# A change to a kernel

A Trainium2 kernel in Tile for eight cores. Each change is traced through the code before it is run; then its result is given, and at the end why.

## The inputs

From the reference program:

~~~python
kernel_name = 'mk_seq_preln_d1_jaxref_r8_e00280'
~~~

The reference program's inputs, by name, type and shape, before any split over the cores:

~~~text
L0_attn_x: bfloat16 [4, 1024, 128]
L0_attn_w_qkv: bfloat16 [128, 384]
L0_attn_b_qkv: bfloat16 [384]
L0_attn_w_out: bfloat16 [128, 128]
L0_attn_b_out: bfloat16 [128]
L0_attn_w1_rpe: bfloat16 [1, 32]
L0_attn_b1_rpe: bfloat16 [32]
L0_attn_w2_rpe: bfloat16 [32, 16]
L0_attn_b2_rpe: bfloat16 [16]
L0_ffn_router_w: bfloat16 [8, 128]
L0_ffn_w_gate: bfloat16 [8, 128, 256]
L0_ffn_w_up: bfloat16 [8, 128, 256]
L0_ffn_w_down: bfloat16 [8, 256, 128]
~~~

## The kernel

This version passes the check below. Parts that the changes do not touch are left out, as marked.

~~~python
import contextlib
import numpy as np
import concourse.bass as bass
from concourse import mybir
F32 = mybir.dt.float32
BF16 = mybir.dt.bfloat16
U32 = mybir.dt.uint32
ACT = mybir.ActivationFunctionType
ALU = mybir.AluOpType
ET = mybir.EngineType
H = 16
COPY01 = (5, 6, 7)
ON_POOL01 = ()
ON_POOL23 = ()
KEPT = 4
LMAX = float(np.log1p(1023.0))
POOL_UNITS = (16, 26, 29, 33, 35, 48, 50, 52, 54, 56)
POOL_AV = (19, 29, 33, 36, 38, 52, 54, 56, 58, 60)
TR = 896
NW = 640
def input_shard_spec():
    return {}
def _bf16(a):
    import ml_dtypes
    return np.asarray(a, np.float32).astype(ml_dtypes.bfloat16)
def _consts(nc):
    def grp(off):
        r = np.concatenate([np.arange(NW) + off, np.arange(NW) + 512 + off]).astype(np.float32)
        rel = (np.sign(r) * np.log1p(np.abs(r))).astype(np.float32)
        return np.repeat(rel.reshape(2, 1, NW), 32, axis=1).reshape(64, NW)
# ... lines 31 to 36 left out
    pack = np.concatenate(
        [np.eye(128, dtype=np.float32), hm, np.tile(np.arange(8, dtype=np.float32), (128, 1))], axis=1
# ... lines 39 to 47 left out
def _rep(ap, n):
    return bass.AP(ap.tensor, ap.offset, [[0, n]] + [list(d) for d in ap.ap])
def kernel(tc, ins, outs):
# ... lines 51 to 55 left out
    fr_d = nc.dram_tensor("fr", [16, 2048], F32)
    eg_d = [nc.dram_tensor("eg0", [32, NW], BF16), nc.dram_tensor("eg1", [32, NW], BF16)]
    with contextlib.ExitStack() as es:
        cst = es.enter_context(tc.tile_pool(name="cst", bufs=1))
        wk = es.enter_context(tc.tile_pool(name="wk", bufs=3))
        pp = es.enter_context(tc.tile_pool(name="pp", bufs=16))
        pq = es.enter_context(tc.tile_pool(name="pq", bufs=4))
        ps = es.enter_context(tc.tile_pool(name="ps", bufs=3, space=bass.MemoryType.PSUM))
        pm = es.enter_context(tc.tile_pool(name="pm", bufs=1, space=bass.MemoryType.PSUM))
        po = es.enter_context(tc.tile_pool(name="po", bufs=1, space=bass.MemoryType.PSUM))
        mano = es.enter_context(contextlib.ExitStack())
        mano.enter_context(tc.manual_schedule(engines={ET.DVE, ET.Pool, ET.SP}))
        def psS(dtype=F32):
            return ps.tile([128, 1024 if dtype == F32 else 2048], dtype, tag="S", name="S")
        def psM(dtype=F32):
            return pm.tile([128, 512 if dtype == F32 else 1024], dtype, tag="M", name="M")
        def ct(shape, dtype, name):
            return cst.tile(shape, dtype, name=name)
# ... lines 74 to 82 left out
        def load_x(row, n0, n1):
            nc.sync.dma_start(
                out=xt[:, n0:n1, :],
                in_=xf[bass.ds(row, 128 * (n1 - n0)), :].rearrange("(n p) c -> p n c", p=128),
            )
# ... lines 88 to 140 left out
        def rpe_weights():
            for c in range(4):
                s = slice(32 * c, 32 * c + 32)
                nc.vector.tensor_copy(out=w2b[s, c % 2, :], in_=w2c[s, :])
            nc.vector.tensor_copy(out=b2f[:], in_=b2c[:])
            nc.gpsimd.tensor_copy(out=w2h[:], in_=w2b[:])
# ... lines 147 to 149 left out
        def bias_hid(reg, rel):
            s = slice(64 * reg, 64 * reg + 64)
            nc.scalar.activation(out=hid[s, :], in_=rel, func=ACT.Relu, scale=w1f[s, :], bias=b1f[s, :])
        def bias_hid1():
            s = slice(64, 128)
            nc.gpsimd.tensor_scalar(
                out=hid[s, :], in0=relt[s, :], scalar1=w1f[s, :], scalar2=b1f[s, :], op0=ALU.mult, op1=ALU.add
            )
            nc.gpsimd.tensor_scalar(out=hid[s, :], in0=hid[s, :], scalar1=0.0, scalar2=None, op0=ALU.max)
        def bias_mm0(f, a, b):
            for c in range(a, b):
                nc.tensor.matmul(
                    out=f[0:32, 128 * c : 128 * c + 128],
                    lhsT=w2b[0:64].rearrange("p a b -> p (a b)"),
                    rhs=hid[0:64, 128 * c : 128 * c + 128],
                    start=True,
                    stop=True,
                )
        hhi = ct([128, NW], BF16, "hhi")
        hlo = ct([128, NW], BF16, "hlo")
        def bias_split():
            s = slice(64, 128)
            nc.gpsimd.tensor_copy(out=hhi[s, :], in_=hid[s, :])
            nc.gpsimd.tensor_tensor(out=hlo[s, :], in0=hid[s, :], in1=hhi[s, :], op=ALU.subtract)
        def bias_mm_split(a, b):
            s = slice(64, 128)
            f = psM()
            for i, hh in enumerate((hhi, hlo)):
                nc.tensor.matmul(
                    out=f[0:32, 0 : b - a],
                    lhsT=w2h[s].rearrange("p a b -> p (a b)"),
                    rhs=hh[s, a:b],
                    start=(i == 0),
                    stop=(i == 1),
                )
            return f
        def bias_exp(reg, f, a=0, b=NW):
            nc.scalar.activation(out=egs[reg][:, a:b], in_=f[0:32, 0 : b - a], func=ACT.Exp, bias=b2f[:])
        def bias_out(reg):
            (nc.sync, nc.scalar)[reg].dma_start(out=eg_d[reg][:, :], in_=egs[reg][:])
        def table(reg, c0, c1, h0=0, h1=H):
            g = c0 // 512
            src = eg_d[reg][16 * g + h0 : 16 * g + h1, c0 - 512 * g : c1 - 512 * g]
            src = bass.AP(src.tensor, src.offset, [[1, 128]] + [list(d) for d in src.ap])
            nc.sync.dma_start(out=tab[reg][:, h0:h1, c0:c1], in_=src)
# ... lines 195 to 200 left out
        def ln_st(a, b):
            for n in range(a, b):
                nc.vector.bn_stats(out=st[:, n, :], in_=xt[:, n, :])
        def ln_mv(a, b):
            for n in range(a, b):
                nc.vector.bn_aggr(out=mv[:, n, :], in_=st[:, n, :])
        def ln_bn(a, b):
            ln_st(a, b)
            ln_mv(a, b)
        def ln_rstd(a, b):
            nc.vector.tensor_scalar(
                out=ve[:, a:b], in0=mv[:, a:b, 1], scalar1=1e-5, scalar2=None, op0=ALU.add
            )
            nc.gpsimd.tensor_tensor(out=rstd[:, a:b], in0=ve[:, a:b], in1=nhalf[:, a:b], op=ALU.pow)
        def ln_apply(a, b, eng=None):
            for n in range(a, b):
                (eng or nc.vector).tensor_scalar(
                    out=xn[:, n, :],
                    in0=xt[:, n, :],
                    scalar1=mv[:, n, 0:1],
                    scalar2=rstd[:, n : n + 1],
                    op0=ALU.subtract,
                    op1=ALU.mult,
                )
        def ln_transpose(a, b):
            tp = psM(BF16)
            for n in range(a, b):
                nc.tensor.transpose(out=tp[:, 128 * (n - a) : 128 * (n - a) + 128], in_=xn[:, n, :], identity=identj)
            return tp
        KT = ct([128, 1024], BF16, "KT")
# ... lines 231 to 234 left out
        def mm_k(ps_, a, b):
            nc.tensor.matmul(out=ps_, lhsT=wqkv[:, 128:256], rhs=xnT[:, 128 * a : 128 * b], start=True, stop=True)
        def mm_q(ps_, a, b):
            nc.tensor.matmul(out=ps_, lhsT=wqkv[:, 0:128], rhs=xnT[:, 128 * a : 128 * b], start=True, stop=True)
        def mm_v(ps_, a, b):
            for n in range(a, b):
                nc.tensor.matmul(
                    out=ps_[:, 128 * (n - a) : 128 * (n - a) + 128],
                    lhsT=xnT[:, 128 * n : 128 * n + 128],
                    rhs=wqkv[:, 256:384],
                    start=True,
                    stop=True,
                )
        def ev_q(ps_, a, b):
            n = b - a
            if a:
                nc.vector.tensor_scalar(
                    out=qT[:, 128 * a : 128 * b].rearrange("p (n c) -> p n c", n=n),
                    in0=ps_.rearrange("p (n c) -> p n c", n=n)[:, :, ::-1],
                    scalar1=bf[:],
                    scalar2=None,
                    op0=ALU.add,
                )
                return
            nc.scalar.activation(
                out=qT[:, 128 * a : 128 * b].rearrange("p (n c) -> p n c", n=n),
                in_=ps_.rearrange("p (n c) -> p n c", n=n)[:, :, ::-1],
                func=ACT.Identity,
                bias=bf[:],
            )
        def ev_v(ps_, a, b):
            nc.vector.tensor_copy(
                out=vaug[:, a:b, :, 0:8].rearrange("p n h d -> p (n h) d"),
                in_=ps_.rearrange("p (m d) -> p m d", d=8),
            )
        def heads_mask(o):
            h = slice(8 * o, 8 * o + 8)
            src = hcol[:, h].rearrange("p (h c) -> p h c", c=1).to_broadcast([128, 8, 128])
            nc.scalar.copy(out=hm01[:, h, :], in_=src)
        def q_mask(o, qt, eng=None):
            h = slice(8 * o, 8 * o + 8)
            q = qT[:, 128 * qt : 128 * qt + 128].rearrange("p (o c) -> p o c", o=1)
            (eng or nc.vector).tensor_tensor(
                out=qexp[:, h, qt, :], in0=q.to_broadcast([128, 8, 128]), in1=hm01[:, h, :], op=ALU.mult
            )
        O_tiles = {}
        gens, head01, gsb = [], [], []
        pend_mul, pend_av, pend_pool = [], [], []
        def kb_of(kp_, k):
            return (3, 7)[kp_ // 2] - 2 * (kp_ % 2) - k
        def unit_qk(qt, kp_, k, o):
            S = psS()
            kb = kb_of(kp_, k)
            for i in range(2):
                nc.tensor.matmul(
                    out=S[:, 512 * i : 512 * i + 512],
                    lhsT=KT[:, 128 * kb : 128 * kb + 128],
                    rhs=qexp[:, 8 * o + 4 * i : 8 * o + 4 * i + 4, qt, :],
                    start=True,
                    stop=True,
                )
            return S
        def unit_exp(qt, kp_, k, o, S):
            P = pp.tile([128, 8, 128], BF16, tag="P", name="P")
            nc.scalar.activation(out=P[:], in_=S[:], func=ACT.Exp, scale=float(1.0 / np.sqrt(8.0)))
            pend_mul.append(((qt, kp_, k, o), P))
        def do_mul(pool=False):
            key, P = pend_mul.pop(-1 if pool else 0)
            qt, kp_, k, o = key
            c0 = 128 * (qt + 2 * (kp_ % 2) + k)
            (nc.gpsimd if pool else nc.vector).tensor_tensor(
                out=P[:], in0=P[:], in1=tab[kp_ // 2][:, 8 * o : 8 * o + 8, c0 : c0 + 128], op=ALU.mult
            )
            (pend_pool if pool else pend_av).append((key, P))
        av_count = {}
        def do_av(pend=None):
            (qt, kp_, k, o), P2 = (pend or pend_av).pop(0)
            if qt not in O_tiles:
                O_tiles[qt] = po.tile([128, H, 9], F32, tag="O", name="O")
                av_count[qt] = 0
            O = O_tiles[qt]
            for hh in range(8):
                h = 8 * o + hh
                nc.tensor.matmul(
                    out=O[:, h, :],
                    lhsT=P2[:, hh, :],
                    rhs=vaug[:, kb_of(kp_, k), h, :],
                    start=(av_count[qt] == 0 and hh == 0),
                    stop=(av_count[qt] >= 14),
                    skip_group_check=True,
                )
            av_count[qt] += 1
            if av_count[qt] == 16:
                norm(O_tiles.pop(qt), onp[:, qt, :].rearrange("p (h d) -> p h d", h=H))
                if qt % 2:
                    gens.append(head(qt - 1, onp[:, qt - 1 : qt + 1, :], xtb[:, qt - 1 : qt + 1, :], qt == 3))
                    if qt == 1:
                        head01.append(gens[-1])
        onp = ct([128, 4, 128], BF16, "onp")
        x2s = ct([128, 4, 128], F32, "x2s")
        x2h = ct([128, 4, 2, 128], BF16, "x2h")
        xTb = ct([128, 4, 128], BF16, "xTb")
        xg = ct([128, 8, 4, 128], BF16, "xg")
        def norm(O, on):
            rec = wk.tile([128, H], F32, name="rec")
            nc.vector.reciprocal(out=rec[:], in_=O[:, :, 8])
            nc.vector.tensor_tensor(
                out=on,
                in0=O[:, :, 0:8],
                in1=rec[:].rearrange("p (h o) -> p h o", o=1).to_broadcast([128, H, 8]),
                op=ALU.mult,
            )
        def head(q, on, xres, last):
            cp = nc.scalar.copy if last else nc.vector.tensor_copy
            two = lambda ap: ap.rearrange("p (n c) -> p n c", n=2)
            t1 = psM(BF16)
            for j in range(2):
                nc.tensor.transpose(out=t1[:, 128 * j : 128 * j + 128], in_=on[:, j, :], identity=identb)
            yield
            onT = wk.tile([128, 256], BF16, name="onT")
            cp(out=onT[:], in_=t1[:, 0:256])
            yp = psM()
            for j in range(2):
                o_ = yp[:, 128 * j : 128 * j + 128]
                nc.tensor.matmul(out=o_, lhsT=onT[:, 128 * j : 128 * j + 128], rhs=wout[:], start=True, stop=True)
            yield
            x2 = x2s[:, q : q + 2, :]
            nc.vector.tensor_tensor(out=x2, in0=two(yp[:, 0:256]), in1=xres, op=ALU.add)
            st2 = wk.tile([128, 2, 6], F32, name="st2")
            mv2 = wk.tile([128, 2, 2], F32, name="mv2")
            for j in range(2):
                nc.vector.bn_stats(out=st2[:, j, :], in_=x2s[:, q + j, :])
                nc.vector.bn_aggr(out=mv2[:, j, :], in_=st2[:, j, :])
            rs2 = wk.tile([128, 2], F32, name="rs2")
            ve2 = wk.tile([128, 2], F32, name="ve2")
            nc.vector.tensor_scalar(out=ve2[:], in0=mv2[:, :, 1], scalar1=1e-5, scalar2=None, op0=ALU.add)
            nc.gpsimd.tensor_tensor(out=rs2[:], in0=ve2[:], in1=nhalf[:, 0:2], op=ALU.pow)
            yield
            xn2 = wk.tile([128, 2, 128], F32, name="xn2")
            t2 = psM()
            for j in range(2):
                nc.vector.tensor_scalar(
                    out=xn2[:, j, :],
                    in0=x2s[:, q + j, :],
                    scalar1=mv2[:, j, 0:1],
                    scalar2=rs2[:, j : j + 1],
                    op0=ALU.subtract,
                    op1=ALU.mult,
                )
                nc.tensor.transpose(out=t2[:, 128 * j : 128 * j + 128], in_=xn2[:, j, :], identity=identf)
            yield
            xTf = wk.tile([128, 256], F32, name="xTf")
            cp(out=xTf[:], in_=t2[:, 0:256])
            if last:
                nc.vector.tensor_copy(out=xTb[:, q : q + 2, :], in_=two(t2[:, 0:256]))
            else:
                nc.gpsimd.tensor_copy(out=xTb[:, q : q + 2, :], in_=two(xTf[:]))
            lp = psM()
            for j in range(2):
                nc.tensor.matmul(
                    out=lp[:, 8 * j : 8 * j + 8],
                    lhsT=pairs(xTf[:], j) if last else xTf[:, 128 * j : 128 * j + 128],
                    rhs=rwf[:],
                    start=True,
                    stop=True,
                )
            yield
            lg = lp
            if not last:
                lg = wk.tile([128, 16], F32, name="lg")
                nc.vector.tensor_copy(out=lg[:], in_=lp[:, 0:16])
            mx = wk.tile([128, 2, 8], F32, name="mx")
            ix = wk.tile([128, 2, 8], U32, name="ix")
            for j in range(2):
                nc.vector.max(out=mx[:, j, :], in_=lg[:, 8 * j : 8 * j + 8])
            for j in range(2):
                nc.vector.max_index(out=ix[:, j, :], in_max=mx[:, j, :], in_values=lg[:, 8 * j : 8 * j + 8])
            ex = wk.tile([128, 2, 2], F32, name="ex")
            nc.gpsimd.tensor_tensor(out=ex[:], in0=inve[:], in1=mx[:, :, 0:2], op=ALU.pow)
            ixf = wk.tile([128, 2, 2], F32, name="ixf")
            nc.vector.tensor_copy(out=ixf[:], in_=ix[:, :, 0:2])
            e0 = wk.tile([128, 2, 2, 8], F32, name="e0")
            nc.vector.tensor_tensor(
                out=e0[:].rearrange("p n k e -> p (n k) e"),
                in0=iota8.rearrange("p (o e) -> p o e", o=1).to_broadcast([128, 4, 8]),
                in1=ixf[:].rearrange("p n (k o) -> p (n k) o", o=1).to_broadcast([128, 4, 8]),
                op=ALU.is_equal,
            )
            yield 0
            sg = wk.tile([128, 2, 2], F32, name="sg")
            sm = wk.tile([128, 2, 1], F32, name="sm")
            nc.vector.tensor_scalar(out=sg[:], in0=ex[:], scalar1=1.0, scalar2=None, op0=ALU.add)
            nc.vector.reciprocal(out=sg[:], in_=sg[:])
            nc.vector.scalar_tensor_tensor(
                out=sm[:], in0=sg[:, :, 0:1], scalar=1e-10, in1=sg[:, :, 1:2], op0=ALU.add, op1=ALU.add
            )
            nc.vector.reciprocal(out=sm[:], in_=sm[:])
            nc.vector.tensor_tensor(out=sg[:], in0=sg[:], in1=sm[:].to_broadcast([128, 2, 2]), op=ALU.mult)
            nc.vector.tensor_tensor(
                out=e0[:].rearrange("p n k e -> p (n k) e"),
                in0=e0[:].rearrange("p n k e -> p (n k) e"),
                in1=sg[:].rearrange("p n (k o) -> p (n k) o", o=1).to_broadcast([128, 4, 8]),
                op=ALU.mult,
            )
            ge = wk.tile([128, 2, 8], F32 if last else BF16, name="ge32" if last else "ge")
            nc.vector.tensor_tensor(out=ge[:], in0=e0[:, :, 0, :], in1=e0[:, :, 1, :], op=ALU.add)
            if last:
                gsb.append(ge)
                yield 1
            def gates(gb, half_, j):
                for i in range(4):
                    nc.tensor.matmul(
                        out=gb[:, 128 * i : 128 * i + 128],
                        lhsT=ge[:, j, 4 * half_ + i : 4 * half_ + i + 1].to_broadcast([128, 128]),
                        rhs=identb,
                        start=True,
                        stop=True,
                    )
            def gated(gb, half_, j, via=False):
                if via:
                    gs = wk.tile([128, 512], BF16, name="gsb")
                    nc.scalar.copy(out=gs[:], in_=gb[:, 0:512])
                    gb = gs
                nc.vector.tensor_tensor(
                    out=xg[:, 4 * half_ : 4 * half_ + 4, q + j, :],
                    in0=gb[:, 0:512].rearrange("p (e t) -> p e t", e=4),
                    in1=xTb[:, q + j : q + j + 1, :].to_broadcast([128, 4, 128]),
                    op=ALU.mult,
                )
            def residual():
                nc.gpsimd.tensor_copy(out=x2h[:, q : q + 2, 0, :], in_=x2s[:, q : q + 2, :])
                nc.gpsimd.tensor_tensor(
                    out=x2h[:, q : q + 2, 1, :],
                    in0=x2s[:, q : q + 2, :],
                    in1=x2h[:, q : q + 2, 0, :],
                    op=ALU.subtract,
                )
            if last:
                residual()
                return
            for half_ in range(2):
                for j in range(2):
                    gb = psM()
                    gates(gb, half_, j)
                    yield
                    gated(gb, half_, j)
            residual()
        def pairs(ap, b):
            return ap.rearrange("p (m b) -> p b m", b=2)[:, b, :]
        u01 = ct([128, KEPT, 512], BF16, "u01")
        def up(out, q, e):
            for k in range(2):
                nc.tensor.matmul(
                    out=out[:, 256 * k : 256 * k + 256],
                    lhsT=wu[:, e, 128 * k : 128 * k + 128],
                    rhs=xg[:, e, q : q + 2, :].rearrange("p n t -> p (n t)"),
                    start=True,
                    stop=True,
                )
        def ups(q=0):
            for e in range(KEPT):
                ub = psM()
                up(ub, q, e)
                yield
                nc.vector.tensor_copy(out=u01[:, e, :], in_=ub[:])
        def silus(q, i):
            g = psS()
            for jj in range(4):
                nc.tensor.matmul(
                    out=g[:, 256 * jj : 256 * jj + 256],
                    lhsT=wg[:, 2 * i + jj // 2, 128 * (jj % 2) : 128 * (jj % 2) + 128],
                    rhs=xTb[:, q : q + 2, :].rearrange("p n t -> p (n t)"),
                    start=True,
                    stop=True,
                )
            th = pp.tile([128, 2, 512], BF16, tag="P", name="th")
            nc.scalar.activation(out=th[:].rearrange("p a b -> p (a b)"), in_=g[:], func=ACT.Silu)
            return th
        def tail23(newY, gsb, copies):
            cnt = [0]
            def acc(lhsT, rhs, out_, last):
                nc.tensor.matmul(
                    out=out_, lhsT=lhsT, rhs=rhs, start=(cnt[0] == 0), stop=last, skip_group_check=True
                )
                cnt[0] += 1
            def residual_in():
                for j in range(2):
                    for hl in range(2):
                        w = identbj[:, (384, 256)[j] : (384, 256)[j] + 256]
                        for b in range(2):
                            acc(pairs(w, b), x2h[:, 2 + j, hl, :], Y[:, 128 * b : 128 * b + 128], False)
            pend = []
            def weigh():
                i, y_ = pend.pop(0)
                for c in range(2):
                    zs = pq.tile([128, 2, 128], BF16, tag="gsb%d" % c, name="zs")
                    e = 2 * i + c
                    eng = "aaaaaaav"[e]
                    yc = y_[:, 256 * c : 256 * c + 256].rearrange("p (b t) -> p b t", b=2)
                    if eng == "a":
                        for b in range(2):
                            nc.scalar.activation(
                                out=zs[:, b, :], in_=yc[:, b, :], func=ACT.Copy, scale=ge[:, b, e : e + 1]
                            )
                    else:
                        (nc.vector if eng == "v" else nc.gpsimd).tensor_tensor(
                            out=zs[:],
                            in0=yc,
                            in1=ge[:, :, e : e + 1].to_broadcast([128, 2, 128]),
                            op=ALU.mult,
                        )
                    acc(identb, zs[:].rearrange("p b t -> p (b t)"), Y[:, 0:256], e == 7)
            gth = {}
            gub = {}
            def g(i):
                gth[i] = silus(2, i)
            def u(i):
                gub[i] = psS()
                for c in range(2):
                    for k in range(2):
                        nc.tensor.matmul(
                            out=gub[i][:, 512 * c + 256 * k : 512 * c + 256 * k + 256],
                            lhsT=wu[:, 2 * i + c, 128 * k : 128 * k + 128],
                            rhs=xTb[:, 2:4, :].rearrange("p n t -> p (n t)"),
                            start=True,
                            stop=True,
                        )
            def m(i, yt):
                th, ub = gth[i], gub[i]
                for c in range(2):
                    uv = ub[:, 512 * c : 512 * c + 512]
                    e = 2 * i + c
                    if e in copies:
                        uc = pq.tile([128, 512], BF16, tag="uc", name="uc")
                        nc.scalar.copy(out=uc[:], in_=uv)
                        uv = uc[:]
                    eng = nc.gpsimd if e in ON_POOL23 else nc.vector
                    eng.tensor_tensor(out=th[:, c, :], in0=th[:, c, :], in1=uv, op=ALU.mult)
                    for b in range(2):
                        for k in range(2):
                            nc.tensor.matmul(
                                out=yt[:, 256 * c + 128 * b : 256 * c + 128 * b + 128],
                                lhsT=pairs(th[:, c, 256 * k : 256 * k + 256], b),
                                rhs=wd[:, e, k, :],
                                start=(k == 0),
                                stop=(k == 1),
                            )
                pend.append((i, yt))
            g(0)
            g(1)
            yield
            g(2)
            yield
            u(0)
            g(3)
            u(1)
            yield
            m(0, psM()[:])
            yield
            ge, Y = gsb[0], newY()
            u(2)
            residual_in()
            m(1, psS()[:, 0:512])
            u(3)
            weigh()
            m(2, psM()[:])
            weigh()
            m(3, psS()[:, 0:512])
            weigh()
            weigh()
            nc.scalar.copy(out=y23[:, 0:128], in_=Y[:, 0:128])
            nc.vector.tensor_copy(out=y23[:, 128:256], in_=Y[:, 128:256])
        def ffn(q, Y, yout, ths):
            cnt = [0]
            def acc(lhs, rhs, last):
                for b in range(2):
                    nc.tensor.matmul(
                        out=Y[:, 128 * b : 128 * b + 128],
                        lhsT=pairs(lhs, b),
                        rhs=rhs,
                        start=(cnt[0] == 0),
                        stop=last,
                        skip_group_check=True,
                    )
                    cnt[0] += 1
            for j in range(2):
                for hl in range(2):
                    acc(identbj[:, (384, 256)[j] : (384, 256)[j] + 256], x2h[:, q + j, hl, :], False)
            ubs = {}
            slot = [None]
            def ahead(n):
                for e in range(KEPT, 8):
                    if e in ubs or len(ubs) >= n:
                        continue
                    i = len(ubs)
                    if i % 2 == 0:
                        slot[0] = psS()
                    ubs[e] = slot[0][:, 512 * (i % 2) : 512 * (i % 2) + 512]
                    up(ubs[e], q, e)
            hTs = []
            for e in range(8):
                if e % 2 == 0:
                    hp = pp.tile([128, 2, 512], BF16, tag="P", name="hT")
                hT = hp[:, e % 2, :]
                if e == 0:
                    ahead(8)
                    for c in COPY01:
                        uc = pq.tile([128, 512], BF16, tag="uc", name="uc")
                        nc.scalar.copy(out=uc[:], in_=ubs[c])
                        ubs[c] = uc[:]
                u = ubs[e] if e in ubs else u01[:, e, :]
                eng = nc.gpsimd if e in ON_POOL01 else nc.vector
                eng.tensor_tensor(out=hT, in0=ths[e // 2][:, e % 2, :], in1=u, op=ALU.mult)
                hTs.append(hT)
                yield
                for i in ([e - 1] if e else []) + ([7] if e == 7 else []):
                    for k in range(2):
                        acc(hTs[i][:, 256 * k : 256 * k + 256], wd[:, i, k, :], i == 7 and k == 1)
            yield
            nc.scalar.copy(out=yout, in_=Y[:, 0:256])
        flag = ct([1, 1], U32, "flag")
        safe = ct([128, 4], F32, "safe")
        def guard():
            G = psM()
            for i in range(2):
                nc.gpsimd.tensor_copy(out=gmask[:, 16 * i : 16 * i + 16], in_=hmask)
            for i in range(2):
                w = wqkv[:, 128 * i : 128 * i + 128]
                nc.tensor.matmul(out=G[:, 128 * i : 128 * i + 128], lhsT=w, rhs=w, start=True, stop=True)
            hx = wk.tile([32, 2], F32, name="hx")
            aw2 = wk.tile([32, 16], F32, name="aw2")
            b2a = wk.tile([16, 1], F32, name="b2a")
            one = wk.tile([128, 1], F32, name="one")
            ba = wk.tile([128, 1], F32, name="ba")
            g_ = nc.gpsimd
            g_.memset(safe[:], 1.0)
            g_.memset(one[:], 1.0)
            def absv(out, in_):
                nc.vector.scalar_tensor_tensor(out=out, in0=in_, scalar=-1.0, in1=in_, op0=ALU.mult, op1=ALU.max)
            absv(hx[:, 0:1], w1f[0:32])
            absv(aw2[:], w2b[0:32, 0, :])
            absv(b2a[:], b2f[0:16])
            absv(ba[:], bf[:])
            g_.tensor_scalar(out=hx[:, 0:1], in0=hx[:, 0:1], scalar1=LMAX, scalar2=b1f[0:32], op0=ALU.mult, op1=ALU.add)
            g_.tensor_scalar(out=hx[:, 0:1], in0=hx[:, 0:1], scalar1=0.0, scalar2=None, op0=ALU.max)
            g_.tensor_scalar(out=safe[:, 3:4], in0=ba[:], scalar1=0.5, scalar2=None, op0=ALU.is_le)
            yield
            ga = wk.tile([128, 2, 128], F32, name="ga")
            nc.vector.tensor_tensor(
                out=ga[:].rearrange("p i (h d) -> p (i h) d", d=8),
                in0=G[:, 0:256].rearrange("p (m d) -> p m d", d=8),
                in1=gmask[:].rearrange("p (m o) -> p m o", o=1).to_broadcast([128, 32, 8]),
                op=ALU.mult,
            )
            yield
            gs = wk.tile([128, 2], F32, name="gs")
            nc.vector.tensor_reduce(
                out=gs[:], in_=ga[:], op=ALU.add, axis=mybir.AxisListType.X, apply_absolute_value=True
            )
            g_.tensor_scalar(out=safe[:, 0:2], in0=gs[:], scalar1=float(0.9 / np.sqrt(8.0)), scalar2=None, op0=ALU.is_le)
            F = psM()
            nc.tensor.matmul(out=F[0:16, 0:1], lhsT=aw2[:], rhs=hx[:, 0:1], start=True, stop=True)
            yield
            nc.vector.tensor_scalar(
                out=safe[0:16, 2:3], in0=F[0:16, 0:1], scalar1=b2a[:], scalar2=24.0, op0=ALU.add, op1=ALU.is_le
            )
            C = psM()
            nc.tensor.matmul(out=C[0:1, 0:4], lhsT=one[:], rhs=safe[:], start=True, stop=True)
            yield
            low = wk.tile([1, 4], F32, name="low")
            nc.vector.tensor_scalar(out=low[:], in0=C[0:1, 0:4], scalar1=127.5, scalar2=None, op0=ALU.is_lt)
            nc.vector.tensor_reduce(out=flag[:], in_=low[:], op=ALU.max, axis=mybir.AxisListType.X)
            yield
        def shifted():
            space = [(t[:].rearrange("p h c -> p (h c)")) for t in tab]
            used = [0, 0]
            def ct(shape, dtype, name):
                n = int(np.prod(shape[1:])) * (2 if dtype == F32 else 1)
                i = 0 if used[0] + n <= H * TR else 1
                ap = space[i][0 : shape[0], used[i] : used[i] + n]
                used[i] += n
                ap = ap.bitcast(F32) if dtype == F32 else ap
                return ap if len(shape) == 2 else ap.rearrange("p (a b) -> p a b", a=shape[1])
            relr = ct([32, 2048], F32, "relr")
            fr = ct([16, 2048], F32, "fr_s")
            nc.sync.dma_start(out=relr[:], in_=_rep(rels_d[0, :], 32))
            nc.scalar.activation(out=relr[:], in_=relr[:], func=ACT.Relu, scale=w1f[0:32, :], bias=b1f[0:32, :])
            for i in range(4):
                f = psM()
                c = slice(512 * i, 512 * i + 512)
                nc.tensor.matmul(out=f[0:16, :], lhsT=w2b[0:32, 0, :], rhs=relr[:, c], start=True, stop=True)
                nc.vector.tensor_scalar(out=fr[:, c], in0=f[0:16, :], scalar1=b2f[0:16], scalar2=None, op0=ALU.add)
            nc.sync.dma_start(out=fr_d[:, :], in_=fr[:])
            wf = ct([128, 384], F32, "wf")
            nc.vector.tensor_copy(out=wf[:], in_=wqkv[:])
            xr = ct([128, 1024], F32, "xr")
            kr = ct([128, 1024], F32, "kr")
            qf = ct([128, 1024], F32, "qf")
            xnf = ct([128, 128], F32, "xnf")
            tabh = ct([128, 1920], F32, "tabh")
            qh = ct([128, 128], F32, "qh")
            sb = ct([128, 1024], F32, "sb")
            mx = wk.tile([128, 8], F32, name="mxs")
            nmx = wk.tile([128, 1], F32, name="nmx")
            rc = wk.tile([128, 1], F32, name="rc")
            pb = ct([128, 1024], BF16, "pb")
            pT = ct([128, 1024], BF16, "pT")
            onall = ct([128, 8, 128], BF16, "onall")
            ong = ct([128, 4, 128], BF16, "ong")
            xres = ct([128, 4, 128], BF16, "xres")
            with tc.For_i(0, 4, 1) as b:
                nc.sync.dma_start(out=xt[:], in_=xf[bass.ds(b * 1024, 1024), :].rearrange("(n p) c -> p n c", p=128))
                ln_bn(0, 8)
                ln_rstd(0, 8)
                for n in range(8):
                    nc.vector.tensor_scalar(
                        out=xnf[:],
# ... lines 752 to 756 left out
                    )
                    tp = psM()
                    nc.tensor.transpose(out=tp[:, 0:128], in_=xnf[:], identity=identf)
                    nc.vector.tensor_copy(out=xr[:, 128 * (7 - n) : 128 * (8 - n)], in_=tp[:, 0:128][:, ::-1])
                for i in range(2):
# ... lines 762 to 770 left out
                    if i == 0:
                        nc.scalar.activation(out=qf[:], in_=qk[:][:, ::-1], func=ACT.Identity, bias=bf[:])
                    else:
                        nc.scalar.copy(out=kr[:], in_=qk[:])
                for n in range(8):
                    vp = psM()
                    nc.tensor.matmul(
                        out=vp[:, 0:128], lhsT=xr[:, 128 * n : 128 * n + 128], rhs=wf[:, 256:384], start=True, stop=True
                    )
                    ev_v(vp[:, 0:128], n, n + 1)
                for h in range(H):
                    src = fr_d[h : h + 1, :]
                    nc.sync.dma_start(out=tabh[:], in_=bass.AP(src.tensor, src.offset, [[1, 128], [1, 1920]]))
                    with tc.For_i(0, 8, 1) as qt:
# ... lines 785 to 791 left out
                        S = psS()
# ... lines 793 to 800 left out
                        nc.scalar.activation(out=pb[:], in_=sb[:], func=ACT.Exp, bias=nmx[:])
                        tp = psM(BF16)
                        for n in range(8):
                            c_ = slice(128 * n, 128 * n + 128)
                            nc.tensor.transpose(out=tp[:, c_], in_=pb[:, c_], identity=identb)
                        nc.vector.tensor_copy(out=pT[:], in_=tp[:])
                        O = po.tile([128, 16], F32, tag="O", name="Os")
# ... lines 808 to 823 left out
                with tc.For_i(0, 2, 1) as g:
# ... lines 825 to 833 left out
                    for q, y in ((0, y01), (2, y23)):
                        Y = po.tile([128, 256], F32, tag="O", name="Y")
# ... lines 836 to 843 left out
        with tc.manual_schedule(engines={ET.PE, ET.Activation}):
# ... lines 845 to 866 left out
            ln_rstd(2, 4)
            qa = psM()
            kv = po.tile([128, 512], F32, tag="O", name="kv")
            mm_q(qa[:, 0:128], 0, 1)
# ... lines 871 to 874 left out
            bias_mm0(f0, 0, 2)
            q_mask(0, 0)
            q_mask(1, 0)
            bias_hid1()
        u_order = [(0, 1, 1, 0), (0, 1, 1, 1), (0, 1, 0, 0), (0, 1, 0, 1)]
        u_order += [(0, 0, k, o) for k in (1, 0) for o in range(2)]
        for qt in range(4):
            for kp_ in range(4):
                for o in range(2):
                    for k in (0, 1):
                        if (qt, kp_, k, o) not in u_order:
                            u_order.append((qt, kp_, k, o))
        wg = ct([128, 8, 256], BF16, "wg")
        wu = ct([128, 8, 256], BF16, "wu")
        wd = ct([128, 8, 2, 128], BF16, "wd")
        brow = ct([1, 128], F32, "brow")
        brow2 = ct([1, 2, 128], BF16, "brow2")
        browb = ct([128, 128], F32, "browb")
        xtb = ct([128, 4, 128], F32, "xtb")
        def with_bias(out, in_):
            for n in range(4):
                nc.gpsimd.tensor_tensor(out=out[:, n, :], in0=in_[:, n, :], in1=browb[:], op=ALU.add)
        rwf = ct([128, 8], F32, "rwf")
        def prologue_rest():
            bias_mm0(f0, 2, 5)
            bias_exp(0, f0)
            bias_out(0)
            table(0, 256, 512, 0, 8)
            table(0, 256, 512, 8, 16)
            table(0, 0, 256, 0, 8)
            table(0, 0, 256, 8, 16)
            ln_apply(2, 4)
            tpb = ln_transpose(2, 4)
            ln_st(4, 8)
            nc.vector.tensor_copy(out=xnT[:, 256:512], in_=tpb[:, 0:256])
            ln_mv(4, 8)
            ln_rstd(4, 8)
            bias_split()
            kb_ = psM()
            mm_k(kb_[:, 0:256], 2, 4)
            nc.vector.tensor_copy(out=KT[:, 256:512], in_=kb_[:, 0:256])
            yield
            ev_v(kv[:, 256:512], 0, 2)
            yield
            ln_apply(4, 8)
            yield
            tpc = ln_transpose(4, 8)
            nc.vector.tensor_copy(out=xnT[:, 512:1024], in_=tpc[:, 0:512])
            kc = psM()
            mm_k(kc[:], 4, 8)
            for c in (256, 0):
                nc.vector.tensor_copy(out=KT[:, 512 + c : 768 + c], in_=kc[:, c : c + 256])
            yield
            vb = psM()
            mm_v(vb[:, 0:256], 2, 4)
            ev_v(vb[:, 0:256], 2, 4)
            f1 = bias_mm_split(0, 512)
            bias_exp(1, f1, 0, 512)
            f2 = bias_mm_split(512, NW)
            bias_exp(1, f2, 512, NW)
            bias_out(1)
            yield
            vc = psM()
            mm_v(vc[:], 4, 8)
            ev_v(vc[:], 4, 8)
            table(1, 0, 256)
            table(1, 256, 512)
            for r in range(2):
                table(r, 512, 640)
            nc.sync.dma_start(out=identbj[:, 256:640], in_=identb_d[:, 256:640])
            nc.sync.dma_start(out=wg[:], in_=ins["L0_ffn_w_gate"].rearrange("e d h -> d e h"))
            nc.sync.dma_start(out=wu[:], in_=ins["L0_ffn_w_up"].rearrange("e d h -> d e h"))
            nc.sync.dma_start(out=wd[:], in_=ins["L0_ffn_w_down"].rearrange("e (k p) d -> p e k d", p=128))
            for r in range(2):
                table(r, 640, 768)
            for r in range(2):
                table(r, 768, 896)
            yield
            qb = psM()
            mm_q(qb[:, 0:384], 1, 4)
            ev_q(qb[:, 0:384], 1, 4)
            q_mask(0, 1, nc.gpsimd)
            q_mask(1, 1, nc.gpsimd)
            yield
            yield
            br = psM()
            nc.tensor.matmul(out=br[0:1, 0:128], lhsT=bqk[:, 2:3], rhs=wout[:], start=True, stop=False)
            nc.tensor.matmul(out=br[0:1, 0:128], lhsT=ones1[:, 0:1], rhs=bout[:], start=False, stop=True)
            nc.vector.tensor_copy(out=brow[:], in_=br[0:1, 0:128])
            nc.vector.tensor_copy(out=brow2[:, 0, :], in_=brow[:])
            nc.vector.tensor_tensor(out=brow2[:, 1, :], in0=brow[:], in1=brow2[:, 0, :], op=ALU.subtract)
            yield
            br = psM()
            for j in range(2):
                nc.tensor.matmul(out=br[:, 0:128], lhsT=ones1[:], rhs=brow2[:, j, :], start=(j == 0), stop=(j == 1))
            nc.vector.tensor_copy(out=browb[:], in_=br[:, 0:128])
            with_bias(xtb, xt[:, 0:4, :])
            nc.vector.tensor_copy(out=rwf[:], in_=rwb[:])
            yield
            yield from guard()
            q_mask(0, 2, nc.gpsimd)
            yield
            yield
            q_mask(1, 2, nc.vector)
            yield
            yield
            q_mask(0, 3, nc.gpsimd)
            yield
            yield
            q_mask(1, 3, nc.vector)
            yield
            yield
        y01 = ct([128, 256], BF16, "y01")
        y23 = ct([128, 256], BF16, "y23")
        def step():
            for g_ in list(gens):
                if next(g_, 1) == 1:
                    gens.remove(g_)
                    if g_ is head01[0]:
                        gens.append(ups())
        N = len(u_order)
        pro = prologue_rest()
        S_q = {m: unit_qk(*u_order[m]) for m in range(2)}
        acto = contextlib.ExitStack()
        for n in range(N):
            if n == 16:
                acto.enter_context(tc.manual_schedule(engines={ET.Activation}))
            next(pro, None)
            unit_exp(*u_order[n], S_q.pop(n))
            for m in (n + 1, n + 2):
                if m < N and m not in S_q and (m == n + 1 or n >= 0):
                    S_q[m] = unit_qk(*u_order[m])
            if n in POOL_UNITS:
                do_mul(True)
            if pend_pool and n in POOL_AV:
                do_av(pend_pool)
            if n >= 4:
                for i in range(2):
                    if len(pend_mul) > 1:
                        do_mul()
                        if len(pend_av) > 1:
                            do_av()
            step()
        while pend_mul:
            do_mul()
        while pend_av:
            do_av()
        acto.close()
        mano.close()
        last = gens.pop()
        e01 = ct([128, 8, 256], BF16, "e01")
        e23 = ct([128, 8, 256], BF16, "e23")
        op = out.rearrange("b t c -> (b t c)").rearrange("(r t c) -> t r c", r=8, c=256)
        tail = contextlib.ExitStack()
        tail.enter_context(tc.manual_schedule(engines={ET.DVE, ET.Activation}))
        Y = po.tile([128, 256], F32, tag="O", name="Y")
        ths = []
        f01 = ffn(0, Y, y01[:], ths)
        f23 = tail23(lambda: po.tile([128, 256], F32, tag="O", name="Y"), gsb, ())
        next(last, None)
        ths.append(silus(0, 0))
        next(last, None)
        ths.append(silus(0, 1))
        ths.append(silus(0, 2))
        ths.append(silus(0, 3))
        next(f01, None)
        next(f01, None)
        next(last, None)
        next(f01, None)
        next(f01, None)
        tail.enter_context(tc.manual_schedule(engines={ET.PE}))
        next(last, None)
        next(f01, None)
        next(last, None)
        next(f23, None)
        next(f01, None)
        next(f23, None)
        next(last, None)
        next(f01, None)
        next(f23, None)
        next(f01, None)
        next(last, None)
        next(f01, None)
        next(f23, None)
        next(f01, None)
        with tc.collective(replica_groups=[list(range(8))], shared_outs=[e01[:], e23[:]], sems=2) as cc:
            pat = "R p f -> S p R f"
            inc = cc.remote_dma_broadcast_einops(e01[:], y01[:], remote_sem=cc.sems[0], repeat=pat)
            next(last, None)
            next(f23, None)
            tail.close()
            cc.wait_inc(cc.sems[0], inc, acquire=[e01[:]])
            nc.sync.dma_start(out=op[0:128], in_=e01[:])
            cc.remote_dma_broadcast_einops(e23[:], y23[:], remote_sem=cc.sems[1], repeat=pat)
            cc.wait_inc(cc.sems[1], inc, acquire=[e23[:]])
        nc.sync.dma_start(out=op[128:256], in_=e23[:])
        fv = nc.values_load(flag[0:1, 0:1], min_val=0, max_val=1)
        with tc.If(fv > 0):
            shifted()
~~~

## The check

Each version is built for the chip and then run in the instruction-level simulator with its race detector on. The run must end, and the outputs must be finite and agree with the reference within bounds. A version can fail by a data race, a semaphore race, a deadlock, NaN or inf, wrong values, a read of memory that it has not written, or a refusal by the build. The simulator fills memory that was never written with NaN and refuses most reads of bytes that still belong to an earlier tile. Tile gives a tile its slot at its first write; tiles of one tag take their slots in the order in which the code first writes them, while other ready work may be reordered; a deadlock over slots is found when the kernel is built.

## Change 1, to the kernel above

~~~diff
--- before.py
+++ after.py
@@ -389,7 +389,7 @@
                 nc.vector.tensor_copy(out=xTb[:, q : q + 2, :], in_=two(t2[:, 0:256]))
             else:
                 nc.gpsimd.tensor_copy(out=xTb[:, q : q + 2, :], in_=two(xTf[:]))
-            lp = psM()
+            lp = t2[:, 256:512] if last else psM()
             for j in range(2):
                 nc.tensor.matmul(
                     out=lp[:, 8 * j : 8 * j + 8],
@@ -510,7 +510,7 @@
             th = pp.tile([128, 2, 512], BF16, tag="P", name="th")
             nc.scalar.activation(out=th[:].rearrange("p a b -> p (a b)"), in_=g[:], func=ACT.Silu)
             return th
-        def tail23(newY, gsb, copies):
+        def tail23(Y, gsb, copies):
             cnt = [0]
             def acc(lhsT, rhs, out_, last):
                 nc.tensor.matmul(
@@ -580,6 +580,8 @@
                                 stop=(k == 1),
                             )
                 pend.append((i, yt))
+            residual_in()
+            yield
             g(0)
             g(1)
             yield
@@ -587,13 +589,12 @@
             yield
             u(0)
             g(3)
+            yield
             u(1)
-            yield
+            ge = gsb[0]
             m(0, psM()[:])
             yield
-            ge, Y = gsb[0], newY()
             u(2)
-            residual_in()
             m(1, psS()[:, 0:512])
             u(3)
             weigh()
@@ -1027,10 +1028,11 @@
         op = out.rearrange("b t c -> (b t c)").rearrange("(r t c) -> t r c", r=8, c=256)
         tail = contextlib.ExitStack()
         tail.enter_context(tc.manual_schedule(engines={ET.DVE, ET.Activation}))
-        Y = po.tile([128, 256], F32, tag="O", name="Y")
+        Y4 = po.tile([128, 512], F32, tag="O", name="Y4")
+        Y = Y4[:, 0:256]
         ths = []
         f01 = ffn(0, Y, y01[:], ths)
-        f23 = tail23(lambda: po.tile([128, 256], F32, tag="O", name="Y"), gsb, ())
+        f23 = tail23(Y4[:, 256:512], gsb, ())
         next(last, None)
         ths.append(silus(0, 0))
         next(last, None)
@@ -1044,6 +1046,7 @@
         next(f01, None)
         tail.enter_context(tc.manual_schedule(engines={ET.PE}))
         next(last, None)
+        next(f23, None)
         next(f01, None)
         next(last, None)
         next(f23, None)
@@ -1052,7 +1055,6 @@
         next(last, None)
         next(f01, None)
         next(f23, None)
-        next(f01, None)
         next(last, None)
         next(f01, None)
         next(f23, None)
~~~

### Trace

1. The hunks, in the diff's order.
   - `head`: for `last`, `lp` becomes `t2[:, 256:512]` (tag M of `pm`, one bank) instead of a new `psM()`.
   - `tail23` signature: `newY` becomes `Y`, a ready access pattern.
   - `tail23` start: `residual_in()` and a `yield` come before `g(0)`. It reads `x2h[:, 2 + j, hl, :]` and writes `Y`.
   - `tail23` middle: a `yield` moves from after `u(1)` to before it, `ge = gsb[0]` comes before `m(0, ...)`, and the late `residual_in()` goes.
   - Tail: `Y4` is [128, 512] F32 in `po`, tag O. `Y` is columns 0:256, and `f23` gets 256:512.
   - Driver: one `next(f23, None)` is added after the first `next(last, None)` that follows the PE entry.
   - Driver: one `next(f01, None)` is removed.

2. `lp` in `t2`. The tile from `psM()` is 512 fp32 wide, 2 KiB. The transposes fill 0:256, and the router logits fill 256:272. Is anything lost through the clearing of written-bits? The logits matmuls use `start=True, stop=True`, and the transposes are complete and are not accumulated further. Clearing touches bits, not data, so `t2[:, 0:256]` stays readable. PE and the readers of `t2` share a bank, and Tile orders same-bank accesses of two engines within a tensor. `lg = lp` is then sliced as `lg[:, 8 * j : 8 * j + 8]`, columns 256:264 and 264:272, inside the tile. This place closes.

3. Size of `Y4`. It takes 512 × 4 = 2048 bytes, one bank, and the earlier `Y` tile is padded to a bank anyway. `pm` and `ps` are unchanged, so space closes. The name `ge` is assigned in `tail23` before its first use in `weigh`, and `Y` is now bound as the parameter.

4. State of `last` at the tail. `head(2, ...)` is appended when the 16th `do_av` of qt 3 is done. In the main loop `do_mul()` runs only under `len(pend_mul) > 1`, so work for qt 3 is left for `while pend_mul` and `while pend_av`. No `step()` follows, so `last` starts from its first line. Its resumes are:
   - 1: transposes into `t1`.
   - 2: `yp`.
   - 3: `x2` and statistics.
   - 4: `xn2` and `t2`.
   - 5: `xTb` and `lp`.
   - 6: up to `yield 0`.
   - 7: `ge`, `gsb.append(ge)`, `yield 1`.
   - 8: `residual()`, then return.

5. The driver after the change, with resume numbers: last 1, last 2, f01 1, f01 2, last 3, f01 3, f01 4, PE entry, last 4, f23 1, f01 5, last 5, f23 2, f01 6, f23 3, last 6, f01 7, f23 4, last 7, f01 8, f23 5, f01 9; then in the collective the broadcast of `y01`, last 8, f23 6.

6. Is `f23` resumed often enough? It now has five yields: after `residual_in`, after `g(1)`, after `g(2)`, after `g(3)`, and after `m(0)`. Six resumes run it to the end. `g(0)` at f23 2 reads `xTb[:, 2:4]`, written at last 5, which precedes it. `ge = gsb[0]` at f23 5 follows last 7. Both close.

7. Who writes `x2h[:, 2:4]` before f23 1? `residual_in` does `acc(pairs(w, b), x2h[:, 2 + j, hl, :], ...)`. The only printed writer of those columns in this path is `residual()` with q = 2: `out=x2h[:, q : q + 2, 0, :]` and index 1. For `last` that is resume 8, inside the collective, after f23 1. The head with q = 0 writes only `x2h[:, 0:2]`. So the eight matmuls are traced before any write of their rhs. Tile takes dependencies from trace order, so the later Pool writes wait for these reads, not the reverse. PE is under manual order by then as well. Formerly `residual_in()` ran in the last resume of `f23`, after last 8, which closed this. Now the read meets bytes never written, on every schedule.

8. Is `f01` resumed often enough? `ffn` yields once per `e` (8 resumes), then resume 9 does `acc` for i = 6 and 7 and meets the final `yield`. Resume 10 would do `nc.scalar.copy(out=yout, in_=Y[:, 0:256])`. The old driver made 4 resumes before the PE entry and 6 after, 10 in all. The new one makes 9. So the copy into `y01` is never emitted before `cc.remote_dma_broadcast_einops(e01[:], y01[:], ...)`. `shifted` also uses `y01`, with lines partly left out, but it is traced after the collective. The broadcast therefore reads a tile that nothing has written: a second read of unwritten memory.

9. Shared bank of `Y4`. Both accumulations have their own `cnt`, and each first matmul has `start=(cnt[0] == 0)`. The Trainium skill's PSUM page says that a first matmul clears the written-bits of the whole 2 KiB bank on the quadrants it writes, so that another open group then overwrites instead of adding. By f01 4 the first half holds the residual and i = 0, 1. At f23 1 the start on columns 256:384 clears those bits. At f01 5 the matmuls of i = 2 come with start False: the k = 0 ones overwrite 0:256, and the sums of the residual and the first two experts are lost. PE order is fixed by the manual schedule, so this too is certain. It would give wrong values in `y01` if `y01` were copied.

10. Weighing. Three faults are certain: the early read of `x2h[:, 2:4]`, the missing write of `y01`, and the cleared bits of the shared bank. In program order the `x2h` read comes first, at f23 1, and the unwritten `y01` is of the same kind. The lost partial sums would be seen only in a comparison at the end, and the reads come before that. If unwritten bytes were followed as values rather than refused, NaN would be the form it takes. The forecast is a read of memory never written.

Verdict before the run: it reads memory that it has not written, or goes out of bounds (chance of passing: 2 in 100).

### Result

The version read memory that it had not written, or went out of bounds.

~~~text
concourse.bass_interp.WorkerFailure: Worker process crashed during simulation: 4 (exit code 1), 6 (exit code 1)
Worker 4 raised RuntimeError: Attempt to read data for sbuf tensor y01_264 (id: 68) accessed memory that's uninitialized
(The other workers' errors are in this exception's `raised`, and on stderr.)
~~~

## Trying a fix

Step 8 already found this fault: `y01_264` on worker 4 is the tile `y01`, which `cc.remote_dma_broadcast_einops(e01[:], y01[:], ...)` reads although `f01` got 9 resumes and its copy comes in the tenth. The output does not print worker 6's own error. Steps 7 and 9 name two more faults, mended here too.

~~~diff
--- before.py
+++ after.py
@@ -370,4 +370,14 @@
             nc.vector.tensor_scalar(out=ve2[:], in0=mv2[:, :, 1], scalar1=1e-5, scalar2=None, op0=ALU.add)
             nc.gpsimd.tensor_tensor(out=rs2[:], in0=ve2[:], in1=nhalf[:, 0:2], op=ALU.pow)
+            def residual():
+                nc.gpsimd.tensor_copy(out=x2h[:, q : q + 2, 0, :], in_=x2s[:, q : q + 2, :])
+                nc.gpsimd.tensor_tensor(
+                    out=x2h[:, q : q + 2, 1, :],
+                    in0=x2s[:, q : q + 2, :],
+                    in1=x2h[:, q : q + 2, 0, :],
+                    op=ALU.subtract,
+                )
+            if last:
+                residual()
             yield
             xn2 = wk.tile([128, 2, 128], F32, name="xn2")
@@ -462,14 +472,5 @@
                     op=ALU.mult,
                 )
-            def residual():
-                nc.gpsimd.tensor_copy(out=x2h[:, q : q + 2, 0, :], in_=x2s[:, q : q + 2, :])
-                nc.gpsimd.tensor_tensor(
-                    out=x2h[:, q : q + 2, 1, :],
-                    in0=x2s[:, q : q + 2, :],
-                    in1=x2h[:, q : q + 2, 0, :],
-                    op=ALU.subtract,
-                )
             if last:
-                residual()
                 return
             for half_ in range(2):
@@ -512,10 +513,8 @@
             return th
         def tail23(Y, gsb, copies):
-            cnt = [0]
             def acc(lhsT, rhs, out_, last):
                 nc.tensor.matmul(
-                    out=out_, lhsT=lhsT, rhs=rhs, start=(cnt[0] == 0), stop=last, skip_group_check=True
-                )
-                cnt[0] += 1
+                    out=out_, lhsT=lhsT, rhs=rhs, start=False, stop=last, skip_group_check=True
+                )
             def residual_in():
                 for j in range(2):
@@ -1056,4 +1055,5 @@
         next(f01, None)
         next(f23, None)
+        next(f01, None)
         next(last, None)
         next(f01, None)
~~~

Ten resumes of `f01` write `y01`. `residual()` at last 3 fills `x2h[:, 2:4]` before f23 1. The sole start on `Y4` is now the first matmul of `f01`, so columns 256:512 begin with clear bits and overwrite. Slots close: `t2` is read at last 6, before `m(0, psM()[:])`, and tag S needs three. A pass is likely. Chance of passing: 84 in 100.

The patched version passed the check.

The run confirms the patch as a whole, in the simulator only; the patched version was not run on a chip. No hunk was tested alone, so the moved `residual()` and `start=False` rest on the code. It cures all three faults, and `Y4`, the early `residual_in()` and `lp` in `t2` stay. It gives up the dropped `f01` resume and the late place of the last head's `residual()`.

## Why change 1 failed

The rule that decides the case comes from the code: a resume emits only the statements up to the next `yield`, so a copy after the last `yield` needs one resume more than there are yields. Before the change the tenth resume protected the broadcast.

A chip would be harmed (not run): by the code, each core would send whatever `y01` held to all eight cores, and `e01` is stored as half of the output.

Two further faults follow from the code; no message showed them. A read traced before its write gets no dependency on it; the late `residual_in()`, after `residual()`, had protected it. And of two accumulations open in one bank and quadrant, only the first issued may start; two `Y` tiles, taken one after the other, had kept them apart. The columns of `f23` are disjoint from those of `f01`, so with `start=False` they find their bits clear and overwrite.

The trace in hindsight. Step 8 decided it: "The new one makes 9" recounts as 4 + 5.

Step 4 is false in "`do_mul()` runs only under `len(pend_mul) > 1`": `if n in POOL_UNITS:` also calls `do_mul(True)`. Its conclusion stands, since 63 is not in `POOL_UNITS` and the guarded calls leave one entry.

Step 10 put the `x2h` read first in program order; worker 4 reported `y01`. No printed message mentions `x2h`, so how the simulator treats that read stays open, as does worker 6's error.

Steps 7 and 9 recount correctly: eight matmuls, and bits cleared after experts 0 and 1. Step 9 says too much in "PE order is fixed by the manual schedule": the first four resumes of `f01` are traced before PE is manual, so the place of their matmuls ahead of f23 1 does not rest on it. The `start=False` of the patch rests on that same order. The patched version has neither fault: `residual()` is emitted at last 3, before f23 1, and no matmul of `f23` into `Y` starts a group.

To carry over. When a change edits the `next` calls that drive a generator emitting instructions, count its yields against the resumes, and check that the statement after the last yield is emitted before its result is read.
